# A change to a kernel

A Trainium2 kernel in raw Bass. Each change is traced through the code before it is run; then its result is given, and at the end why.

## The inputs

From the reference program:

~~~python
kernel_name = 'mk_xattn_ffn_d1_seqx_r2_2a8f8b'
~~~

The reference program's inputs, by name, type and shape:

~~~text
x: float32 [32, 256, 512]
ctx_1024: float32 [32, 256, 512]
mask_SxS2_bk0: bool [256, 256]
L0_xattn_wq: float32 [512, 512]
L0_xattn_bq: float32 [512]
L0_xattn_wk: float32 [512, 512]
L0_xattn_bk: float32 [512]
L0_xattn_wv: float32 [512, 512]
L0_xattn_bv: float32 [512]
L0_xattn_wo: float32 [512, 512]
L0_xattn_bo: float32 [512]
L0_ffn_w_gate: float32 [512, 8]
L0_ffn_c_fc: float32 [8, 512, 1536]
L0_ffn_c_proj: float32 [8, 768, 512]
~~~

## The kernel

This version passes the check below. Parts that the changes do not touch are left out, as marked.

~~~python
import concourse.bass as bass
from concourse import mybir
F32 = mybir.dt.float32
F32R = mybir.dt.float32r
BF16 = mybir.dt.bfloat16
I32 = mybir.dt.int32
U32 = mybir.dt.uint32
U8 = mybir.dt.uint8
ALU = mybir.AluOpType
ACT = mybir.ActivationFunctionType
X_AXIS = mybir.AxisListType.X
P = 128
BATCH, SEQ, D = 32, 256, 512
HEADS, DK = 16, 32
TILES = SEQ // P
DC = D // P
HPC = P // DK
TOKENS = BATCH * SEQ
EXPERTS, TOP_K, CAPACITY = 8, 2, 2048
DFF = 3 * D
GATE = DFF // 2
MC = GATE // P
SLOTS = CAPACITY // P
CHUNK = 512
CT = CHUNK // P
GROUPS = P // DK
QUARTERED = 16 * GROUPS * GROUPS
CHUNKS = CAPACITY // CHUNK
AHEAD = 2
PIECE = 2
PIECES = MC // PIECE
LN_EPS = 1e-5
MASKED = 1e9
OVER = float(1 << 20)
SCALE = float(DK) ** -0.5
RING = 8
PASSES = ((0, 0), (0, 1), (1, 0))
HALVES = 2
W_ORDER = (1, 0, 2, 3)
def need(eng, sem, value):
    if isinstance(value, int) and value <= 0:
        return
    eng.wait_ge(sem, value)
def is_step(n, number):
    return isinstance(n, int) and n == number
def settle(eng):
    eng.nop(nofuse=True)
def attention_block(nc, x, ctx_t, mask, w_attn, b_qk, b_v, b_o, w_gate, out, xn2_rows, table):
# ... lines 49 to 52 left out
    with ExitStack() as stack:
        def sb(name, shape, dt=F32):
            return stack.enter_context(nc.sbuf_tensor(name, shape, dt))
        def ps(name, shape):
            return stack.enter_context(nc.psum_tensor(name, shape, F32))
        def sem(name):
            return stack.enter_context(nc.semaphore(name))
# ... lines 60 to 70 left out
        ident = sb("ident", [P, P])
        before = sb("before", [P, P], BF16)
# ... lines 73 to 80 left out
        xt = [sb("xt_hi", [P, DC, SEQ], F32R), sb("xt_lo", [P, DC, SEQ], F32R)]
# ... lines 82 to 91 left out
        low = sb("low", [P, RING, TILES])
# ... lines 93 to 142 left out
        xt_hi_done = sem("xt_hi_done")
        xt_split = sem("xt_split")
# ... lines 145 to 191 left out
        STEPS = range(-2, BATCH + 3)
        def has(n):
            return 0 <= n < BATCH
        def load_c(eng, b):
            need(eng, ct_split, b * DC)
            settle(eng)
            eng.dma_start(cin[:, :, :], ctx_t[b]).then_inc(c_loaded, 16)
        def load_x(eng, b):
            need(eng, xn_ready, b - 1)
            need(eng, xbo_ready, (b - 1) * TILES)
            settle(eng)
            eng.dma_start(xin[:, b % 2, :, :], x_rows[b]).then_inc(x_loaded[b % 2], 16)
        with nc.Block() as block:
            @block.sync
            def _(sp):
                def load_w(i):
                    sp.dma_start(w_raw[i], w_attn[W_ORDER[i]]).then_inc(w_loaded[i], 16)
                def move(g):
                    need(sp, attended, g - 1)
                    if g == 0:
                        sp.wait_ge(w_split, 4)
                    for a in range(GROUPS):
                        settle(sp)
                        sp.wait_ge(turned, g // 2 * GROUPS + a + 1)
                        for j in range(GROUPS):
                            sp.dma_start(probs_m[a * DK:(a + 1) * DK, j, :],
                                         blocks[j * DK:(j + 1) * DK, a, :]).then_inc(moved, 16)
                load_x(sp, 0)
                load_c(sp, 0)
                load_w(0)
                sp.wait_ge(wg_cleared, 1)
                sp.dma_start(wg[:, :, 0:EXPERTS], w_gate).then_inc(setup_loaded, 16)
                sp.dma_start(bias_qk[:, :, :], b_qk).then_inc(setup_loaded, 16)
                sp.dma_start(bias_v[:, :], b_v).then_inc(setup_loaded, 16)
                sp.dma_start(bias_o[:, :], b_o).then_inc(setup_loaded, 16)
                sp.dma_start(mask_u8[:, :, :], mask.rearrange("(t p) k -> p t k", p=P)).then_inc(setup_loaded, 16)
                for i in range(1, 4):
                    load_w(i)
                sp.wait_ge(pool_const, 8)
                for e in range(EXPERTS):
                    sp.dma_start(table[e * CAPACITY:(e + 1) * CAPACITY, :].rearrange(
                        "(p s) r -> p s r", p=P), default_rec[:, :, :]).then_inc(defaults_stored, 16)
                sp.dma_start(out[TOKENS:TOKENS + P, :], zeros).then_inc(defaults_stored, 16)
                sp.dma_start(xn2_rows[TOKENS:TOKENS + P, :], zeros).then_inc(defaults_stored, 16)
                for g in range(0, BATCH * DC, 2):
                    move(g)
                sp.wait_ge(defaults_stored, 16 * (EXPERTS + 2))
                sp.wait_ge(x2_stored, 16 * BATCH)
                sp.wait_ge(xn2_stored, 16 * BATCH)
            @block.gpsimd
            def _(pool):
                nc.gpsimd.memset(wg[:, :, :], 0.0).then_inc(wg_cleared, 1)
                nc.gpsimd.memset(ident[:, :], 0.0).then_inc(pool_const, 1)
                nc.gpsimd.memset(before[:, :], 0.0).then_inc(pool_const, 1)
                nc.gpsimd.memset(zeros, 0.0).then_inc(pool_const, 1)
                nc.gpsimd.iota(default_rec[:, :, 0], pattern=[[0, SLOTS]], base=TOKENS,
                               channel_multiplier=1).then_inc(pool_const, 1)
                nc.gpsimd.iota(default_rec[:, :, 1], pattern=[[0, SLOTS]], base=0,
                               channel_multiplier=0).then_inc(pool_const, 1)
                nc.gpsimd.memset(half_pow[:, :], -0.5).then_inc(pool_const, 1)
                pool.wait_ge(pool_const, 6)
                nc.gpsimd.affine_select(out=ident[:, :], in_=ident[:, :], compare_op=ALU.not_equal, fill=1.0,
                                        base=0, pattern=[[-1, P]], channel_multiplier=1).then_inc(pool_const, 1)
                nc.gpsimd.affine_select(out=before[:, :], in_=before[:, :], compare_op=ALU.is_ge, fill=1.0,
                                        base=0, pattern=[[-1, P]], channel_multiplier=1).then_inc(pool_const, 1)
                nc.gpsimd.iota(expert_ids[:, :], pattern=[[1, EXPERTS]], base=0, channel_multiplier=0,
                               allow_small_or_imprecise_dtypes=True).then_inc(pool_const, 1)
                nc.gpsimd.iota(list_base[:, :, :], pattern=[[0, TILES], [CAPACITY, EXPERTS]], base=0,
                               channel_multiplier=0, allow_small_or_imprecise_dtypes=True).then_inc(pool_const, 1)
                nc.gpsimd.iota(tok_ids[:, :], pattern=[[P, TILES]], base=0, channel_multiplier=1,
                               allow_small_or_imprecise_dtypes=True).then_inc(pool_const, 1)
                nc.gpsimd.memset(sum_parts[:, :], 0.0).then_inc(sum_parts_ready, 1)
                for c in range(DC):
                    pool.wait_ge(sum_parts_ready, c + 1)
                    nc.gpsimd.affine_select(out=sum_parts[:, :], in_=sum_parts[:, :], compare_op=ALU.not_equal,
                                            fill=1.0, base=-c * DK, pattern=[[-1, EXPERTS]],
                                            channel_multiplier=1).then_inc(sum_parts_ready, 1)
                def records(b, i):
                    t, k = divmod(i, TOP_K)
                    pool.wait_ge(rec_ready, b + 1)
                    settle(pool)
                    nc.gpsimd.indirect_dma_start(
                        out=table[:, :],
                        out_offset=bass.IndirectOffsetOnAxis(ap=place_i[:, t, k:k + 1].bitcast(U32), axis=0),
                        in_=rec[:, t, k, :], in_offset=None, bounds_check=EXPERTS * CAPACITY - 1,
                        oob_is_err=False).then_inc(rec_stored, 16)
                def root(which, b, var_done, chain, rstd_done, used):
                    pool.wait_ge(var_done, b + 1)
                    need(pool, used, b)
                    settle(pool)
                    nc.gpsimd.tensor_scalar(shifted[:, which, :], moments[:, which, :, 1], LN_EPS, 0.0,
                                            ALU.add, ALU.add).then_inc(chain, 1)
                    pool.wait_ge(chain, b + 1)
                    nc.gpsimd.tensor_tensor(rstd[:, which, :], shifted[:, which, :], half_pow[:, :],
                                            ALU.pow).then_inc(rstd_done, 1)
                def split_c(b, c):
                    if c == 0:
                        pool.wait_ge(c_loaded, b * 16 + 16)
                        need(pool, v_full, TILES * (b - 1))
                        settle(pool)
                    nc.gpsimd.tensor_scalar(ct[0][:, b % 2, c, :], cin[:, c, :], 1.0, 1.0, ALU.mult,
                                            ALU.mult).then_inc(ct_hi_done, 1)
                    pool.wait_ge(ct_hi_done, b * DC + c + 1)
                    nc.gpsimd.tensor_tensor(ct[1][:, b % 2, c, :], cin[:, c, :],
                                            ct[0][:, b % 2, c, :].bitcast(F32),
                                            ALU.subtract).then_inc(ct_split, 1)
                def add_bias(b):
                    pool.wait_ge(x_loaded[b % 2], 16 * (b // 2 + 1))
                    if b == 0:
                        pool.wait_ge(setup_loaded, 80)
                        pool.wait_ge(defaults_stored, 16 * (EXPERTS + 2))
                    need(pool, x2_ready, b * TILES)
                    settle(pool)
                    for t in range(TILES):
                        nc.gpsimd.tensor_tensor(x_bo[:, t, :], xin[:, b % 2, t, :], bias_o[:, :],
                                                ALU.add).then_inc(xbo_ready, 1)
                def scale(g):
                    r = g % RING
                    pool.wait_ge(inverted, g + 1)
                    settle(pool)
                    for t in range(TILES):
                        last = nc.gpsimd.tensor_scalar(probs[:, r, t, :], probs[:, r, t, :],
                                                       row_inv[:, r, t:t + 1], 1.0, ALU.mult, ALU.mult)
                    last.then_inc(normed, 1)
# ... lines 316 to 343 left out
            def _(act):
                def weights_hi(i):
                    m = W_ORDER[i]
                    act.wait_ge(w_loaded[i], 16)
                    nc.scalar.activation(w_hi[:, m, :, :], w_raw[i], ACT.Copy,
                                         scale=1.0 if m else -SCALE).then_inc(w_hi_done, 1)
                def x_hi(b, t):
                    if t == 0:
                        need(act, q_full, b * 2)
                    act.wait_ge(xt_full, b * TILES + t + 1)
                    nc.scalar.copy(xt[0][:, :, t * P:(t + 1) * P], bank_a[:, :].rearrange(
                        "p (c i) -> p c i", c=DC)).then_inc(xt_hi_done, 1)
                def x2t_out(b, t):
                    if t == 0:
                        act.wait_ge(x2_stored, b * 16 + 16)
                    act.wait_ge(x2t_full, b * TILES + t + 1)
                    nc.scalar.copy(x2t[:, :, t * P:(t + 1) * P], bank_a[:, :].rearrange(
                        "p (c i) -> p c i", c=DC)).then_inc(x2t_ready, 1)
                def qk_out(which, b, half, bank):
                    act.wait_ge((q_full, k_full)[which], b * 2 + half + 1)
                    need(act, scored, (b - 1) * DC)
                    if b == 0:
                        act.wait_ge(dve_const, 4)
                        act.wait_ge(setup_loaded, 80)
                    for i in range(2):
                        m = half * 2 + i
                        nc.scalar.activation(qk[:, b % 2, which, m, :], bank[:, i * SEQ:(i + 1) * SEQ], ACT.Identity,
                                             bias=bias_qk[:, which, m:m + 1]).then_inc((q_ready, k_ready)[which], 1)
                def v_out(b, t):
                    act.wait_ge(v_full, b * TILES + t + 1)
                    if t == 0:
                        need(act, attended, (b - 1) * DC)
                    nc.scalar.copy(v[:, b % 2, t, :], (bank_b, bank_c)[t][:, :]).then_inc(v_ready, 1)
                def turned_out(g, r):
                    act.wait_ge(pe_turned, g // 2 * HPC + r + 1)
                    if r == 0:
                        need(act, attended, g - 1)
                    nc.scalar.copy(probs_t[:, r, :, :], scores_ps[r][:, :, :]).then_inc(pe_copied, 1)
                def attn_hi(g):
                    c = g % DC
                    act.wait_ge(attended, g // 2 * 2 + 2)
                    if c == 0:
                        need(act, wo_full, g // DC * TILES)
                    nc.scalar.activation(at[0][:, c, :], attn_ps[:, c % 2 * SEQ:(c % 2 + 1) * SEQ], ACT.Identity,
                                         bias=bias_v[:, c:c + 1]).then_inc(at_hi_done, 1)
                def exponents(g):
                    r = g % RING
                    act.wait_ge(masked, g + 1)
                    for t in range(TILES):
                        last = nc.scalar.activation(probs[:, r, t, :], probs[:, r, t, :],
                                                    ACT.Exp, scale=-1.0, bias=low[:, r, t:t + 1],
                                                    accum_out=row_sum[:, r, t:t + 1])
                    last.then_inc(exped, 1)
                def step(n):
# ... lines 398 to 433 left out
                    if late:
                        act.wait_ge(gate_full, n - 1)
                        need(act, logits_full, n - 2)
                        nc.scalar.copy(gate_parts[:, :], bank_a[:, 0:SEQ]).then_inc(gate_copied, 1)
                    if tail:
                        attn_hi(g - 2)
# ... lines 440 to 484 left out
            def _(dve):
                nc.vector.memset(ones[:, :], 1.0).then_inc(dve_const, 1)
                nc.vector.memset(members_before[:, :], 0.0).then_inc(dve_const, 1)
                ROUTE = 16
                def moments_of(which, b, source, chain, var_done):
                    for t in range(TILES):
                        nc.vector.bn_stats(stats[:, which, t, :], source[:, t, :]).then_inc(chain, 1)
                    dve.wait_ge(chain, (b + 1) * TILES)
                    settle(dve)
                    for t in range(TILES):
                        last = nc.vector.bn_aggr(moments[:, which, t, :], stats[:, which, t, :])
                    last.then_inc(var_done, 1)
                def normalise(which, source, dst, done):
                    for t in range(TILES):
                        last = nc.vector.tensor_scalar(dst[:, t, :], source[:, t, :], moments[:, which, t, 0:1],
                                                       rstd[:, which, t:t + 1], ALU.subtract, ALU.mult)
                    last.then_inc(done, 1)
                def normalise_x(b):
                    dve.wait_ge(ln1_rstd, b + 1)
                    need(dve, xt_full, b * TILES)
                    normalise(0, xin[:, b % 2], xn, xn_ready)
                def normalise_x2(b):
                    dve.wait_ge(ln2_rstd, b + 1)
                    need(dve, xn2_stored, b * 16)
                    need(dve, x2t_full, b * TILES)
                    normalise(1, x2, xn2, xn2_ready)
                def moments_x(b):
                    dve.wait_ge(x_loaded[b % 2], 16 * (b // 2 + 1))
                    settle(dve)
                    need(dve, xn_ready, b)
                    moments_of(0, b, xin[:, b % 2], ln1_step, ln1_var)
                def split_w(i):
                    m = W_ORDER[i]
                    dve.wait_ge(w_hi_done, i + 1)
                    nc.vector.scalar_tensor_tensor(w_lo[:, m, :, :], w_raw[i], 1.0 if m else -SCALE,
                                                   w_hi[:, m, :, :].bitcast(F32), ALU.mult,
                                                   ALU.subtract).then_inc(w_split, 1)
                def attn_lo(g):
                    c = g % DC
                    dve.wait_ge(at_hi_done, g // 2 * 2 + 2)
                    nc.vector.scalar_tensor_tensor(
                        at[1][:, c, :], attn_ps[:, c % 2 * SEQ:(c % 2 + 1) * SEQ], bias_v[:, c:c + 1],
                        at[0][:, c, :].bitcast(F32), ALU.add, ALU.subtract).then_inc(at_split, 1)
                def x_lo(b, t):
                    dve.wait_ge(xt_hi_done, b * TILES + t + 1)
                    nc.vector.tensor_tensor(xt[1][:, :, t * P:(t + 1) * P],
                                            bank_a[:, :].rearrange("p (c i) -> p c i", c=DC),
                                            xt[0][:, :, t * P:(t + 1) * P].bitcast(F32),
                                            ALU.subtract).then_inc(xt_split, 1)
                def mask_scores(g):
                    r = g % RING
# ... lines 536 to 548 left out
                def invert(g):
                    r = g % RING
                    dve.wait_ge(exped, g + 1)
                    nc.vector.reciprocal(row_inv[:, r, :], row_sum[:, r, :]).then_inc(inverted, 1)
                def turn(g, a):
                    dve.wait_ge(normed, (g + 1) * HPC)
                    if a == 0:
                        need(dve, moved, QUARTERED * (g // 2))
                    of = probs[:, g % 2 * HPC:g % 2 * HPC + HPC, :, :].rearrange("p h t k -> p (h t k)").rearrange(
                        "p (b a l) -> p b a l", a=GROUPS, l=DK)
                    nc.vector.transpose(blocks[:, a, :].rearrange("p (b l) -> p b l", l=DK),
                                        of[:, :, a, :]).then_inc(turned, 1)
                def x2_out(b, t):
                    dve.wait_ge(wo_full, b * TILES + t + 1)
                    if t == 0:
                        dve.wait_ge(xbo_ready, (b + 1) * TILES)
                        need(dve, logits_full, b)
                    nc.vector.tensor_tensor(x2[:, t, :], (bank_b, bank_c)[t][:, :], x_bo[:, t, :],
                                            ALU.add).then_inc(x2_ready, 1)
                def moments_x2(b):
                    dve.wait_ge(x2_ready, (b + 1) * TILES)
                    settle(dve)
                    need(dve, xn2_ready, b)
                    moments_of(1, b, x2, ln2_step, ln2_var)
                def logits_out(b):
                    dve.wait_ge(logits_full, b + 1)
                    need(dve, route_step, b * ROUTE)
                    nc.vector.tensor_copy(logits[:, :, :], bank_a[:, 0:TILES * EXPERTS].rearrange(
                        "p (t e) -> p t e", e=EXPERTS)).then_inc(logits_copied, 1)
                def route(b):
# ... lines 579 to 582 left out
                    for t in range(TILES):
                        nc.vector.max(top[:, t, :], logits[:, t, :]).then_inc(route_step, 1)
                    dve.wait_ge(route_step, base + 2)
                    settle(dve)
                    for t in range(TILES):
                        nc.vector.max_index(top_at[:, t, :], top[:, t, :],
                                            logits[:, t, :]).then_inc(route_step, 1)
                    nc.vector.tensor_tensor(fall[:, :, :], top[:, :, :],
                                            top[:, :, 0:1].to_broadcast([P, TILES, 8]),
                                            ALU.subtract).then_inc(fall_ready, 1)
                    dve.wait_ge(route_step, base + 4)
                    nc.vector.tensor_copy(top_id[:, :, :], top_at[:, :, 0:TOP_K]).then_inc(route_step, 1)
                    dve.wait_ge(route_step, base + 5)
                    for k in range(TOP_K):
                        nc.vector.tensor_tensor(
# ... lines 598 to 600 left out
                            ALU.is_equal).then_inc(route_step, 1)
                    dve.wait_ge(route_step, base + 7)
                    nc.vector.tensor_tensor(member[:, :, :], chosen[:, :, 0, :], chosen[:, :, 1, :],
                                            ALU.add).then_inc(member_ready, 1)
                def place_out(b):
                    dve.wait_ge(place_full, b + 1)
                    need(dve, rec_ready, b)
                    places = bank_a[:, 0:TILES * EXPERTS].rearrange("p (t e) -> p t e", e=EXPERTS)
                    nc.vector.tensor_scalar(over[:, :, :], places, float(CAPACITY), OVER, ALU.is_ge,
                                            ALU.mult).then_inc(route_step, 1)
                    nc.vector.tensor_tensor(place[:, :, :], places, list_base[:, :, :],
                                            ALU.add).then_inc(place_used, 1)
                def record(b):
# ... lines 614 to 618 left out
                    nc.vector.tensor_tensor(place[:, :, :], place[:, :, :], over[:, :, :],
                                            ALU.add).then_inc(route_step, 1)
                    dve.wait_ge(route_step, base + 1)
                    nc.vector.reciprocal(weight_inv[:, :], weight_sum[:, :]).then_inc(route_step, 1)
                    dve.wait_ge(route_step, base + 2)
                    for k in range(TOP_K):
                        last = nc.vector.tensor_tensor(place_k[:, :, k, :], chosen[:, :, k, :], place[:, :, :],
                                                       ALU.mult)
                    last.then_inc(place_step, 1)
                    dve.wait_ge(route_step, base + 3)
                    need(dve, rec_stored, b * 16 * TILES * TOP_K)
                    nc.vector.tensor_tensor(rec[:, :, :, 1].bitcast(F32), weight_exp[:, :, 0:TOP_K],
# ... lines 631 to 637 left out
                    dve.wait_ge(place_step, b * 2 + 2)
                    dve.wait_ge(route_step, base + 5)
                    nc.vector.tensor_copy(place_i[:, :, :], place_f[:, :, :]).then_inc(rec_ready, 1)
                    nc.vector.tensor_scalar(tok_ids[:, :], tok_ids[:, :], float(SEQ), None,
                                            ALU.add).then_inc(route_step, 1)
                    for t in range(TILES):
                        if t:
                            dve.wait_ge(route_step, base + 7)
                        nc.vector.tensor_tensor(members_before[:, :], members_before[:, :], member[:, t, :],
                                                ALU.add).then_inc(route_step, 1)
# ... lines 648 to 666 left out
                    def scores(g):
                        for r in range(HPC):
                            mask_scores(g * HPC + r)
                            if r >= 2:
                                invert(g * HPC + r - 2)
# ... lines 672 to 736 left out
            def _(pe):
                pe.wait_ge(pool_const, 11)
                def transposed(source, t, done):
                    for c in range(DC):
                        last = nc.tensor.transpose(bank_a[:, c * P:(c + 1) * P], source[:, t, c * P:(c + 1) * P],
                                                   ident[:, :])
                    last.then_inc(done, 1)
                def x_turn(b, t):
                    pe.wait_ge(xn_ready, b + 1)
                    if t:
                        pe.wait_ge(xt_split, b * TILES + 1)
                    else:
                        need(pe, logits_copied, b - 2)
                        need(pe, xt_split, b * TILES)
                    transposed(xn, t, xt_full)
                def x2_turn(b, t):
                    pe.wait_ge(xn2_ready, b + 1)
                    if t:
                        pe.wait_ge(x2t_ready, b * TILES + 1)
                    else:
                        need(pe, place_used, b)
                        if b == 0:
                            pe.wait_ge(xt_split, 3 * TILES)
                    transposed(xn2, t, x2t_full)
                def probs_turn(g, r):
                    if r == 0:
                        pe.wait_ge(normed, (g + 1) * HPC)
                    if g + 1 < BATCH * DC:
                        pe.wait_ge(masked, (g + 1) * HPC + r + 1)
                    for u in range(TILES):
                        for t in range(TILES):
                            last = nc.tensor.transpose(scores_ps[r][:, u, t * P:(t + 1) * P],
                                                       probs[:, (g * HPC + r) % RING, t, u * P:(u + 1) * P],
                                                       ident[:, :])
                    last.then_inc(pe_turned, 1)
                def columns(bank, i, m, matrix, rhs):
                    first = True
                    for c in range(DC):
                        for a, b in PASSES:
                            last = nc.tensor.matmul(bank[:, i * SEQ:(i + 1) * SEQ],
                                                    w_parts[a][:, matrix, c, m * P:(m + 1) * P], rhs[b][:, c, :],
                                                    start=first, stop=(c == DC - 1 and (a, b) == PASSES[-1]))
                            first = False
                    return last
                def rows(bank, matrix, lhs, t, done, half, split=None, base=0):
                    chunks = range(half * DC // HALVES, (half + 1) * DC // HALVES)
                    first = half == 0
                    for c in chunks:
                        if split is not None:
                            pe.wait_ge(split, base + c + 1)
                        for a, b in PASSES:
                            last = nc.tensor.matmul(bank[:, :], lhs[a][:, c, t * P:(t + 1) * P],
# ... lines 789 to 793 left out
                def attend(g):
# ... lines 795 to 798 left out
                    else:
                        pe.wait_ge(moved, QUARTERED * (g // 2 + 1))
                        need(pe, at_split, g)
                        of = probs_m[:, :, :].rearrange("p j (h t u l) -> p h u t j l", h=HPC, t=TILES, u=TILES)
# ... lines 803 to 823 left out
                def keys(b, m):
                    bank = (bank_b, bank_c)[m // 2]
                    if m == 0:
                        if b == 0:
                            pe.wait_ge(w_split, 1)
                        pe.wait_ge(ct_split, (b + 1) * DC)
                        need(pe, v_ready, (b - 1) * TILES + 1)
                    if m == 2:
                        need(pe, v_ready, b * TILES)
                    last = columns(bank, m % 2, m, 1, [part[:, b % 2, :, :] for part in ct])
                    if m % 2:
                        last.then_inc(k_full, 1)
                def queries(b, m):
                    bank = (bank_b, bank_c)[m // 2]
                    if m == 0:
                        if b == 0:
                            pe.wait_ge(w_split, 2)
                        pe.wait_ge(xt_split, (b + 1) * TILES)
                    if m % 2 == 0:
                        if b >= 2:
# ... lines 844 to 849 left out
                def values(b, t, half):
                    if half == 0:
                        if b == 0:
                            pe.wait_ge(w_split, 3)
                        if t == 0:
                            pe.wait_ge(ct_split, (b + 1) * DC)
                        pe.wait_ge(q_ready, b * DC + 2 * t + 2)
                    rows((bank_b, bank_c)[t], 2, [part[:, b % 2] for part in ct], t, v_full, half)
                def outputs(b, t, half):
                    if half == 0:
                        if b == 0 and t == 0:
                            pe.wait_ge(w_split, 4)
                        if has(b + 2):
                            pe.wait_ge(k_ready, (b + 2) * DC + 2 * t + 2)
                        elif has(b + 1):
                            pe.wait_ge(v_ready, (b + 1) * TILES + t + 1)
                        else:
                            pe.wait_ge(x2_ready, (b - 1) * TILES + t + 1)
                    rows((bank_b, bank_c)[t], 3, at, t, wo_full, half, at_split, b * DC)
                def gate(b):
                    if b == 0:
                        pe.wait_ge(setup_loaded, 80)
                        pe.wait_ge(dve_const, 6)
                    pe.wait_ge(x2t_ready, (b + 1) * TILES)
                    for c in range(DC):
                        last = nc.tensor.matmul(bank_a[c * DK:(c + 1) * DK, 0:SEQ], wg[:, c, :],
                                                x2t[:, c, :], start=True, stop=True)
                    last.then_inc(gate_full, 1)
                def gate_sum(b):
                    if b == 0:
                        pe.wait_ge(sum_parts_ready, DC + 1)
                    pe.wait_ge(gate_copied, b + 1)
                    for t in range(TILES):
                        last = nc.tensor.matmul(bank_a[:, t * EXPERTS:(t + 1) * EXPERTS],
                                                gate_parts[:, t * P:(t + 1) * P], sum_parts[:, :],
                                                start=True, stop=True)
                    last.then_inc(logits_full, 1)
                def places(b):
                    pe.wait_ge(member_ready, b + 1)
                    if has(b + 3):
                        pe.wait_ge(xt_split, (b + 4) * TILES)
                    need(pe, route_step, b * 16)
                    for t in range(TILES):
# ... lines 893 to 965 left out
def expert_block(nc, c_fc, c_proj, out, xn2_rows, table):
    from contextlib import ExitStack
    with ExitStack() as stack:
        def sb(name, shape, dt=F32):
            return stack.enter_context(nc.sbuf_tensor(name, shape, dt))
        def ps(name, shape):
            return stack.enter_context(nc.psum_tensor(name, shape, F32))
        def sem(name):
            return stack.enter_context(nc.semaphore(name))
        fc_raw = sb("fc_raw", [P, DC * 2, GATE])
        fc = [sb("fc_hi", [P, DC * 2, GATE], F32R), sb("fc_lo", [P, DC * 2, GATE], F32R)]
        pj_raw = sb("pj_raw", [P, MC, D])
        pj = [sb("pj_hi", [P, MC, D], F32R), sb("pj_lo", [P, MC, D], F32R)]
        lists = sb("lists", [P, EXPERTS, SLOTS, 2], I32)
        gather_ids = sb("gather_ids", [P, SLOTS, 2], I32)
        recs = sb("recs", [P, SLOTS, 2], I32)
        xg = sb("xg", [P, 2, CT, D])
        x_quarters = sb("x_quarters", [P, CT, GROUPS, P])
        x_turned = sb("x_turned", [P, CHUNK])
        xt = [sb("xe_hi", [P, 2, DC, CHUNK], F32R), sb("xe_lo", [P, 2, DC, CHUNK], F32R)]
        act_part = sb("act_part", [P, 2, CHUNK])
        hidden = sb("hidden", [P, 2, CHUNK])
        ht = [sb("ht_hi", [P, MC, CHUNK], F32R), sb("ht_lo", [P, MC, CHUNK], F32R)]
        y = sb("y", [P, CT, D])
        def x_turn(later, c):
            return (x_turned[:, :], hidden[:, 0, :], hidden[:, 1, :], act_part[:, 0, :])[0 if later else c]
        a_ps = [ps(f"a_ps{i}", [P, CHUNK]) for i in range(2)]
        g_ps = [ps(f"g_ps{i}", [P, CHUNK]) for i in range(2)]
        y_ps = [ps(f"y_ps{i}", [P, D]) for i in range(2)]
        lists_loaded = sem("lists_loaded")
        fc_loaded = [sem(f"fc_loaded{j}") for j in range(PIECES)]
        pj_loaded = sem("pj_loaded")
        fc_hi_done = sem("fc_hi_done")
        fc_split = sem("fc_split")
        pj_hi_done = sem("pj_hi_done")
        pj_split = sem("pj_split")
        ids_ready = sem("ids_ready")
        recs_ready = sem("recs_ready")
        gathered = [sem(f"gathered{i}") for i in range(2)]
        quartered = sem("quartered")
        x_turned_done = sem("x_turned_done")
        xt_hi_done = sem("xe_hi_done")
        xt_split = sem("xe_split")
        up_done = sem("up_done")
        silu_done = sem("silu_done")
        gated = sem("gated")
        ht_hi_done = sem("ht_hi_done")
        ht_split = sem("ht_split")
        down_done = sem("down_done")
        y_ready = sem("y_ready")
        added = sem("added")
        def experts(eng, expert):
            expert(0, False)
            with eng.Fori(1, EXPERTS - 1) as e:
                expert(e, False)
            expert(EXPERTS - 1, True)
        with nc.Block() as block:
            @block.sync
            def _(sp):
                sp.dma_start(lists[:, :, :, :], table.rearrange("(e p s) r -> p e s r", p=P, s=SLOTS)).then_inc(
                    lists_loaded, 16)
                def load_fc(e, j):
                    cols = slice(j * PIECE * P, (j + 1) * PIECE * P)
                    sp.dma_start(fc_raw[:, :, cols], c_fc[e].rearrange(
                        "p c (h i) -> p (c h) i", h=2)[:, :, cols]).then_inc(fc_loaded[j], 16)
                def quarter(q):
                    e, i = divmod(q, CHUNKS)
                    sp.wait_ge(gathered[i % 2], e * (8 * CT * CHUNKS) + 16 * CT * (i // 2 + 1))
                    need(sp, x_turned_done, q * DC)
                    settle(sp)
                    for j in range(GROUPS):
                        for a in range(GROUPS):
                            sp.dma_start(x_quarters[a * DK:(a + 1) * DK, :, j, :],
                                         xg[j * DK:(j + 1) * DK, i % 2, :, a * P:(a + 1) * P]).then_inc(quartered, 16)
                load_fc(0, 0)
                quarter(0)
                for j in range(1, PIECES):
                    load_fc(0, j)
                sp.dma_start(pj_raw[:, :, :], c_proj[0]).then_inc(pj_loaded, 16)
                for q in range(EXPERTS * CHUNKS - 1):
                    quarter(q + 1)
                    e, i = divmod(q, CHUNKS)
                    if e + 1 < EXPERTS:
                        if i < PIECES:
                            sp.wait_ge(fc_split, (e + 1) * MC)
                        else:
                            sp.wait_ge(pj_split, (e + 1) * MC)
                        sp.wait_ge(up_done, q * MC + MC // 2)
                        settle(sp)
                        if i < PIECES:
                            load_fc(e + 1, i)
                        else:
                            sp.dma_start(pj_raw[:, :, :], c_proj[e + 1]).then_inc(pj_loaded, 16)
            @block.gpsimd
            def _(pool):
                pool.wait_ge(lists_loaded, 16)
                def gather(q, e, i):
                    par = i % 2
                    rows = slice(i * CT, (i + 1) * CT)
                    if is_step(e, 0):
                        pass
                    elif i // 2:
                        pool.wait_ge(gathered[par], e * (8 * CT * CHUNKS))
                    else:
                        pool.wait_ge(gathered[par], e * (8 * CT * CHUNKS) - 16 * CT)
                    nc.gpsimd.tensor_copy(gather_ids[:, rows, :], lists[:, e, rows, :]).then_inc(ids_ready, 1)
                    pool.wait_ge(ids_ready, q + 1)
                    need(pool, quartered, (q - 1) * QUARTERED)
                    settle(pool)
                    for t in range(CT):
                        nc.gpsimd.indirect_dma_start(
                            out=xg[:, par, t, :], out_offset=None, in_=xn2_rows[:, :],
                            in_offset=bass.IndirectOffsetOnAxis(
                                ap=gather_ids[:, i * CT + t, 0:1].bitcast(U32), axis=0)).then_inc(gathered[par], 16)
                gather(0, 0, 0)
                gather(1, 0, 1)
                def expert(e, final):
                    for i in range(CHUNKS):
                        q = e * CHUNKS + i
                        if i < CHUNKS - AHEAD:
                            gather(q + AHEAD, e, i + AHEAD)
                        elif not final:
                            gather(q + AHEAD, e + 1, i + AHEAD - CHUNKS)
                        if i == 0:
                            need(pool, added, e * (16 * SLOTS))
                            settle(pool)
                            nc.gpsimd.tensor_copy(recs[:, :, :], lists[:, e, :, :]).then_inc(recs_ready, 1)
                            pool.wait_ge(recs_ready, e + 1)
                            settle(pool)
                        for t in range(CT):
                            need(pool, y_ready, q * CT + t + 1)
                            settle(pool)
                            need(pool, added, q * (16 * CT) + 16 * t)
                            settle(pool)
                            nc.gpsimd.indirect_dma_start(
                                out=out[:, :],
                                out_offset=bass.IndirectOffsetOnAxis(
                                    ap=recs[:, i * CT + t, 0:1].bitcast(U32), axis=0),
                                in_=y[:, t, :], in_offset=None, compute_op=ALU.add).then_inc(added, 16)
                experts(pool, expert)
                need(pool, added, 16 * EXPERTS * SLOTS)
            @block.scalar
            def _(act):
                def fc_hi(e, m):
                    act.wait_ge(fc_loaded[m // PIECE], e * 16 + 16)
                    need(act, up_done, e * (CHUNKS * MC) + (m + 1 - MC))
                    cols = slice(m * P, (m + 1) * P)
                    nc.scalar.copy(fc[0][:, :, cols], fc_raw[:, :, cols]).then_inc(fc_hi_done, 1)
                def pj_hi(e, k):
                    act.wait_ge(pj_loaded, e * 16 + 16)
                    need(act, down_done, e * SLOTS)
                    nc.scalar.copy(pj[0][:, k, :], pj_raw[:, k, :]).then_inc(pj_hi_done, 1)
                def turn(q, par, c):
                    need(act, up_done, (q - 1) * MC)
                    act.wait_ge(x_turned_done, q * DC + c + 1)
                    nc.scalar.copy(xt[0][:, par, c, :], x_turn(0 if is_step(q, 0) else 1, c)).then_inc(xt_hi_done, 1)
                fc_hi(0, 0)
                for c in range(DC):
                    turn(0, 0, c)
                for m in range(1, MC):
                    fc_hi(0, m)
                def expert(e, final):
                    for i in range(CHUNKS):
                        q = e * CHUNKS + i
                        for m in range(MC):
                            if i == 0:
                                pj_hi(e, m)
                            if m >= MC - DC and (i < CHUNKS - 1 or not final):
                                turn(q + 1, (i + 1) % 2, m - (MC - DC))
                            need(act, up_done, q * MC + m + 1)
                            need(act, gated, q * MC + m - 1)
                            nc.scalar.activation(act_part[:, m % 2, :], a_ps[m % 2][:, :],
                                                 ACT.Silu).then_inc(silu_done, 1)
                            need(act, gated, q * MC + m + 1)
                            need(act, down_done, q * CT)
                            nc.scalar.copy(ht[0][:, m, :], hidden[:, m % 2, :]).then_inc(ht_hi_done, 1)
                        for t in range(CT):
                            if i == CHUNKS - 1 and not final and t < MC // 2:
                                fc_hi(e + 1, 2 * t)
                                fc_hi(e + 1, 2 * t + 1)
                            need(act, down_done, q * CT + t + 1)
                            need(act, added, q * (16 * CT))
                            act.wait_ge(recs_ready, e + 1)
                            nc.scalar.activation(y[:, t, :], y_ps[t % 2][:, :], ACT.Copy,
                                                 scale=recs[:, i * CT + t, 1:2].bitcast(F32)).then_inc(y_ready, 1)
                experts(act, expert)
            @block.vector
            def _(dve):
                def low(dst, source, hi, done):
                    nc.vector.tensor_tensor(dst, source, hi.bitcast(F32), ALU.subtract).then_inc(done, 1)
                def fc_lo(e, m):
                    dve.wait_ge(fc_hi_done, e * MC + m + 1)
                    cols = slice(m * P, (m + 1) * P)
                    low(fc[1][:, :, cols], fc_raw[:, :, cols], fc[0][:, :, cols], fc_split)
                def turn(q, par, c):
                    if c == 0:
                        dve.wait_ge(quartered, q * QUARTERED + QUARTERED)
                    if not is_step(q, 0):
                        dve.wait_ge(xt_split, q * DC + c)
                    nc.vector.transpose(x_turn(0 if is_step(q, 0) else 1, c).rearrange("p (g l) -> p g l", l=DK),
                                        x_quarters[:, :, :, c * DK:(c + 1) * DK].rearrange(
                                            "p t j l -> p (t j) l")).then_inc(x_turned_done, 1)
                def turn_lo(q, par, c):
                    dve.wait_ge(xt_hi_done, q * DC + c + 1)
                    low(xt[1][:, par, c, :], x_turn(0 if is_step(q, 0) else 1, c), xt[0][:, par, c, :], xt_split)
                fc_lo(0, 0)
                for c in range(DC):
                    turn(0, 0, c)
                    if c:
                        turn_lo(0, 0, c - 1)
                turn_lo(0, 0, DC - 1)
                for m in range(1, MC):
                    fc_lo(0, m)
                def expert(e, final):
                    for i in range(CHUNKS):
                        q = e * CHUNKS + i
                        for m in range(MC):
                            if i == 0:
                                dve.wait_ge(pj_hi_done, e * MC + m + 1)
                                low(pj[1][:, m, :], pj_raw[:, m, :], pj[0][:, m, :], pj_split)
                            if m >= MC - DC and (i < CHUNKS - 1 or not final):
                                turn(q + 1, (i + 1) % 2, m - (MC - DC))
                            dve.wait_ge(silu_done, q * MC + m + 1)
                            nc.vector.tensor_tensor(hidden[:, m % 2, :], act_part[:, m % 2, :], g_ps[m % 2][:, :],
                                                    ALU.mult).then_inc(gated, 1)
                            dve.wait_ge(ht_hi_done, q * MC + m + 1)
                            low(ht[1][:, m, :], hidden[:, m % 2, :], ht[0][:, m, :], ht_split)
                            if m >= MC - DC and (i < CHUNKS - 1 or not final):
                                turn_lo(q + 1, (i + 1) % 2, m - (MC - DC))
                        if i == CHUNKS - 1 and not final:
                            for m in range(MC):
                                fc_lo(e + 1, m)
                experts(dve, expert)
            @block.tensor
            def _(pe):
                def expert(e, final):
                    for i in range(CHUNKS):
                        q = e * CHUNKS + i
                        need(pe, xt_split, q * DC + DC)
                        for m in range(MC):
                            if i == 0:
                                pe.wait_ge(fc_split, e * MC + m + 1)
                            need(pe, gated, q * MC + m - 1)
                            for bank, half in ((a_ps[m % 2], 0), (g_ps[m % 2], 1)):
                                first = True
                                for c in range(DC):
                                    for a, b in PASSES:
                                        last = nc.tensor.matmul(bank[:, :],
                                                                fc[a][:, c * 2 + half, m * P:(m + 1) * P],
                                                                xt[b][:, i % 2, c, :], start=first,
                                                                stop=(c == DC - 1 and (a, b) == PASSES[-1]))
                                        first = False
                            last.then_inc(up_done, 1)
                        if i == 0:
                            pe.wait_ge(pj_split, e * MC + MC)
                        for t in range(CT):
                            need(pe, y_ready, q * CT + t - 1)
                            first = True
                            for m in range(MC):
                                if t == 0:
                                    pe.wait_ge(ht_split, q * MC + m + 1)
                                for a, b in PASSES:
                                    last = nc.tensor.matmul(y_ps[t % 2][:, :], ht[a][:, m, t * P:(t + 1) * P],
                                                            pj[b][:, m, :], start=first,
                                                            stop=(m == MC - 1 and (a, b) == PASSES[-1]))
                                    first = False
                            last.then_inc(down_done, 1)
                experts(pe, expert)
def build(nc, x, ctx_t, mask, w_attn, b_qk, b_v, b_o, w_gate, c_fc, c_proj, out):
    xn2_rows = nc.dram_tensor("xn2_rows", [TOKENS + P, D], F32, kind="Internal").ap()
    table = nc.dram_tensor("table", [EXPERTS * CAPACITY, 2], I32, kind="Internal").ap()
    attention_block(nc, x, ctx_t, mask, w_attn, b_qk, b_v, b_o, w_gate, out, xn2_rows, table)
    expert_block(nc, c_fc, c_proj, out, xn2_rows, table)
def kernel(**inputs):
# ... lines 1240 to 1242 left out
    def rows_to_partitions(a, chunks):
        a = a.reshape(a.shape[:-2] + (chunks, P, a.shape[-1]))
        return np.ascontiguousarray(np.swapaxes(a, -3, -2))
    got = {k: np.asarray(a) for k, a in inputs.items()}
# ... lines 1247 to 1262 left out
    args = [nc.dram_tensor(f"in_{n}", a.shape, mybir.dt.from_np(a.dtype), kind="ExternalInput").ap()
            for n, a in arrays.items()]
    out = nc.dram_tensor("out", [TOKENS + P, D], F32, kind="ExternalOutput").ap()
# ... lines 1266 to 1269 left out
~~~

## The check

Each version is built for the chip and then run in the instruction-level simulator with its race detector on. The run must end, and the outputs must be finite and agree with the reference within bounds. A version can fail by a data race, a semaphore race, a deadlock, NaN or inf, wrong values, a read of memory that it has not written, or a refusal by the build. The simulator fills memory that was never written with NaN and refuses most reads of bytes that still belong to an earlier tile. The race detector takes semaphore waits and drains, with what follows from them, as order. Queue order serves between TensorE's matmuls and transposes, except in the row-tile case below; on another engine it does not order a compute instruction's write after an earlier compute instruction's read, whatever the distance. It also counts as data races, when nothing orders them, two engines on one PSUM bank and 32-partition quadrant, reads included; two matmuls from different row tiles of one tiling mode into one bank and quadrant; and two Pool instructions in which different Q7 cores both read or both write the same 16 partitions, the cores being counted from each operand's start partition. A wait on an engine's compute instruction covers its earlier compute instructions. Most reads of SBUF or PSUM bytes last written under another tensor's name are refused, padding included.

## Change 1, to the kernel above

~~~diff
--- before.py
+++ after.py
@@ -987,10 +987,10 @@
         hidden = sb("hidden", [P, 2, CHUNK])
         ht = [sb("ht_hi", [P, MC, CHUNK], F32R), sb("ht_lo", [P, MC, CHUNK], F32R)]
         y = sb("y", [P, CT, D])
-        def x_turn(later, c):
-            return (x_turned[:, :], hidden[:, 0, :], hidden[:, 1, :], act_part[:, 0, :])[0 if later else c]
+        ident = act_part[:, 0, 0:P]
         a_ps = [ps(f"a_ps{i}", [P, CHUNK]) for i in range(2)]
         g_ps = [ps(f"g_ps{i}", [P, CHUNK]) for i in range(2)]
+        first_ps = a_ps + g_ps
         y_ps = [ps(f"y_ps{i}", [P, D]) for i in range(2)]
         lists_loaded = sem("lists_loaded")
         fc_loaded = [sem(f"fc_loaded{j}") for j in range(PIECES)]
@@ -1003,6 +1003,8 @@
         recs_ready = sem("recs_ready")
         gathered = [sem(f"gathered{i}") for i in range(2)]
         quartered = sem("quartered")
+        ident_ready = sem("ident_ready")
+        first_turned = sem("first_turned")
         x_turned_done = sem("x_turned_done")
         xt_hi_done = sem("xe_hi_done")
         xt_split = sem("xe_split")
@@ -1031,14 +1033,15 @@
                 def quarter(q):
                     e, i = divmod(q, CHUNKS)
                     sp.wait_ge(gathered[i % 2], e * (8 * CT * CHUNKS) + 16 * CT * (i // 2 + 1))
-                    need(sp, x_turned_done, q * DC)
+                    need(sp, x_turned_done, (q - 1) * DC)
                     settle(sp)
                     for j in range(GROUPS):
                         for a in range(GROUPS):
                             sp.dma_start(x_quarters[a * DK:(a + 1) * DK, :, j, :],
                                          xg[j * DK:(j + 1) * DK, i % 2, :, a * P:(a + 1) * P]).then_inc(quartered, 16)
                 load_fc(0, 0)
-                quarter(0)
+                sp.wait_ge(gathered[0], 16 * CT)
+                settle(sp)
                 for j in range(1, PIECES):
                     load_fc(0, j)
                 sp.dma_start(pj_raw[:, :, :], c_proj[0]).then_inc(pj_loaded, 16)
@@ -1058,6 +1061,10 @@
                             sp.dma_start(pj_raw[:, :, :], c_proj[e + 1]).then_inc(pj_loaded, 16)
             @block.gpsimd
             def _(pool):
+                nc.gpsimd.memset(ident, 0.0).then_inc(ident_ready, 1)
+                pool.wait_ge(ident_ready, 1)
+                nc.gpsimd.affine_select(out=ident, in_=ident, compare_op=ALU.not_equal, fill=1.0,
+                                        base=0, pattern=[[-1, P]], channel_multiplier=1).then_inc(ident_ready, 1)
                 pool.wait_ge(lists_loaded, 16)
                 def gather(q, e, i):
                     par = i % 2
@@ -1070,7 +1077,9 @@
                         pool.wait_ge(gathered[par], e * (8 * CT * CHUNKS) - 16 * CT)
                     nc.gpsimd.tensor_copy(gather_ids[:, rows, :], lists[:, e, rows, :]).then_inc(ids_ready, 1)
                     pool.wait_ge(ids_ready, q + 1)
-                    need(pool, quartered, (q - 1) * QUARTERED)
+                    if is_step(q, 2):
+                        pool.wait_ge(first_turned, DC)
+                    need(pool, quartered, (q - 2) * QUARTERED)
                     settle(pool)
                     for t in range(CT):
                         nc.gpsimd.indirect_dma_start(
@@ -1117,11 +1126,14 @@
                     nc.scalar.copy(pj[0][:, k, :], pj_raw[:, k, :]).then_inc(pj_hi_done, 1)
                 def turn(q, par, c):
                     need(act, up_done, (q - 1) * MC)
-                    act.wait_ge(x_turned_done, q * DC + c + 1)
-                    nc.scalar.copy(xt[0][:, par, c, :], x_turn(0 if is_step(q, 0) else 1, c)).then_inc(xt_hi_done, 1)
+                    act.wait_ge(x_turned_done, (q - 1) * DC + c + 1)
+                    nc.scalar.copy(xt[0][:, par, c, :], x_turned[:, :]).then_inc(xt_hi_done, 1)
+                def first_turn(c):
+                    act.wait_ge(first_turned, c + 1)
+                    nc.scalar.copy(xt[0][:, 0, c, :], first_ps[c][:, :]).then_inc(xt_hi_done, 1)
                 fc_hi(0, 0)
                 for c in range(DC):
-                    turn(0, 0, c)
+                    first_turn(c)
                 for m in range(1, MC):
                     fc_hi(0, m)
                 def expert(e, final):
@@ -1159,21 +1171,20 @@
                     low(fc[1][:, :, cols], fc_raw[:, :, cols], fc[0][:, :, cols], fc_split)
                 def turn(q, par, c):
                     if c == 0:
-                        dve.wait_ge(quartered, q * QUARTERED + QUARTERED)
-                    if not is_step(q, 0):
-                        dve.wait_ge(xt_split, q * DC + c)
-                    nc.vector.transpose(x_turn(0 if is_step(q, 0) else 1, c).rearrange("p (g l) -> p g l", l=DK),
+                        dve.wait_ge(quartered, q * QUARTERED)
+                    dve.wait_ge(xt_split, q * DC + c)
+                    nc.vector.transpose(x_turned[:, :].rearrange("p (g l) -> p g l", l=DK),
                                         x_quarters[:, :, :, c * DK:(c + 1) * DK].rearrange(
                                             "p t j l -> p (t j) l")).then_inc(x_turned_done, 1)
                 def turn_lo(q, par, c):
                     dve.wait_ge(xt_hi_done, q * DC + c + 1)
-                    low(xt[1][:, par, c, :], x_turn(0 if is_step(q, 0) else 1, c), xt[0][:, par, c, :], xt_split)
+                    low(xt[1][:, par, c, :], x_turned[:, :], xt[0][:, par, c, :], xt_split)
+                def first_lo(c):
+                    dve.wait_ge(xt_hi_done, c + 1)
+                    low(xt[1][:, 0, c, :], first_ps[c][:, :], xt[0][:, 0, c, :], xt_split)
                 fc_lo(0, 0)
                 for c in range(DC):
-                    turn(0, 0, c)
-                    if c:
-                        turn_lo(0, 0, c - 1)
-                turn_lo(0, 0, DC - 1)
+                    first_lo(c)
                 for m in range(1, MC):
                     fc_lo(0, m)
                 def expert(e, final):
@@ -1198,6 +1209,13 @@
                 experts(dve, expert)
             @block.tensor
             def _(pe):
+                pe.wait_ge(ident_ready, 2)
+                pe.wait_ge(gathered[0], 16 * CT)
+                for c in range(DC):
+                    for t in range(CT):
+                        last = nc.tensor.transpose(first_ps[c][:, t * P:(t + 1) * P], xg[:, 0, t, :].rearrange(
+                            "p (a c l) -> p c a l", c=DC, l=DK)[:, c], ident)
+                    last.then_inc(first_turned, 1)
                 def expert(e, final):
                     for i in range(CHUNKS):
                         q = e * CHUNKS + i
~~~

### Trace

1. The hunks in order.
- Names: `x_turn` goes. `ident = act_part[:, 0, 0:P]` and `first_ps = a_ps + g_ps` (four banks) come.
- Semaphores `ident_ready` and `first_turned` are new.
- SP: `quarter` waits `x_turned_done` at `(q - 1) * DC`. `quarter(0)` becomes a wait `gathered[0] >= 64` and a settle.
- Pool: memset and affine_select build `ident`. `gather` waits `first_turned` for q = 2 and `quartered` at `(q - 2) * QUARTERED`.
- ACT: `turn` counts from q = 1 and reads `x_turned`. `first_turn(c)` reads `first_ps[c]`.
- DVE: `turn` and `turn_lo` use `x_turned` only. `first_lo(c)` reads `first_ps[c]`.
- PE: 16 transposes of `xg[:, 0]` into `first_ps`, with `first_turned` once per c.

2. Does the PE transpose give the same layout as the removed path? Formerly `x_quarters[a*32+p', t, j, w]` held `xg[j*32+p', t, a*128+w]`. The 32x32 transpose over `w = c*32+l` put that at partition a*32+l, column t*128+j*32+p'. Now `"p (a c l) -> p c a l"` with c=4, l=32 gives a=4, and `[:, c]` picks features a*128+c*32+l in the order (a, l). Transposed, feature a*128+c*32+l lands on partition a*32+l, and token p of tile t on column t*128+p. Both agree, so chunk 0 still matches the weight layout and the later chunks.

3. Who writes the identity before its read? Pool: `memset(ident, 0.0)` brings `ident_ready` to 1, `pool.wait_ge(ident_ready, 1)`, then affine_select brings it to 2; the parameters are those of the first block's `ident`. PE waits `ident_ready, 2`. The bytes carry the name `act_part` for both writer and reader, and the tile is F32 like `xg`.

4. Can ACT overwrite the identity while PE still reads it? The first writer of `act_part[:, 0, :]` is the Silu at q=0, m=0, behind `need(act, up_done, 1)`. That increment is on a PE matmul issued after all transposes, and a wait on it covers them. Ordered.

5. Is all of `xg[:, 0]` landed, and kept? PE waits `gathered[0] >= 64`, the sum of four gathers of 16. The next increments of `gathered[0]` come from gather 2, which waits `first_turned >= 4`, met only after PE passed its wait and finished reading. So 64 can be met only by the first four DMAs, and the overwrite of slot 0 follows the last read.

6. SP also waits `gathered[0] >= 64`, and gather 2 no longer depends on SP having passed. Is that a semaphore race? When gather 2 starts, all four first DMAs have already landed, so the wait cannot be met by a partial mixture. It is a monotone wait that may be overtaken. The earlier version has the like: Pool's `quartered >= 512` before gather 3 can be overtaken by quarter 2's increments, since that needs only gather 2 and `x_turned_done`. Its purpose here is merely to delay the later loads of fc and of `c_proj`. No race follows.

7. Shifted counts, by hand.
- quarter(1): `gathered[1] >= 64`; `need` with 0 is skipped, and `x_quarters` has no earlier reader. It brings `quartered` to 256.
- DVE turn(1, 0): `quartered >= 256`, `xt_split >= 4` (the four first_lo). It increments `x_turned_done` to 1; ACT turn(1, 0) waits 0+0+1 = 1. `xt_hi_done` goes 4 to 5, and turn_lo waits 1*4+0+1 = 5.
- quarter(2): `x_turned_done >= 4`, meaning turn(1) is complete.
- gather 3: `quartered >= 256`, so quarter 1 has read slot 1. gather 4 (e=1): 512, so quarter 2 has read slot 0.
- Middle, q=14: turn waits 14*256, the sum of quarters 1 to 14. Quarter 15 waits `x_turned_done >= 56`, turns 1 to 14, so it cannot feed that wait early.
- Last, q=31: turn waits 7936 = 31*256; gather 31 waits 29*256, quarters 1 to 29, same parity as 31.
All agree.

8. Inside the `Fori`, q is symbolic, so `is_step(q, 2)` is False. Gather 2 is issued only from `expert(0, False)` at i=0, with plain integers, so the wait is emitted where needed.

9. Is the single `x_turned` safe? turn(q, c) waits `xt_split >= q*4+c`, so turn_lo of the previous c is done; that one waited for ACT's copy through `xt_hi_done`. Both readers finish before the write. The same wait stood there for q >= 1; chunk 0 no longer uses the buffer. `hidden` is now first written by the gating product, before `ht_hi` reads it.

10. PSUM. PE writes bank `first_ps[c]` and increments after t=3, so all 512 columns are written. ACT waits `first_turned >= c+1`; DVE waits `xt_hi_done >= c+1`, after ACT has left that bank. PE goes on in bank c+1, another bank. The first up matmul into `a_ps[0]` waits `need(pe, xt_split, 4)`, so all four banks have been read. Between PE, ACT and DVE no bank is shared at once.

11. Operand legality. Fp32 transposes into fp32 PSUM are used by the first block too. The input has two free dims (4 by 32, step 128 and 1), 128 columns, all from partition 0; SBUF operands take a 4-D pattern by the Trainium skill's SBUF page. Whether the builder's transpose accepts a two-dim free pattern against a flat 128-column output is not printed; the skill does not say. ACT and DVE may read PSUM, and DVE has only one PSUM input. The output is F32R in SBUF, as before.

12. Deadlock at the start? Pool needs only `lists_loaded`. SP issues lists and `load_fc(0, 0)` before its wait. ACT and DVE handle fc piece 0, column 0, then wait on PE, which needs Pool only. SP's remaining loads follow gather 0. Gather 2 needs PE's transposes, which precede all matmuls. quarter(1) needs gather 1, issued before `expert`. No cycle.

13. First accesses of the block: Pool's memset now precedes `lists_loaded`, but SP's `lists` DMA already writes SBUF at the block's start with no wait, so the block boundary must order it against the first block.

14. Forecast: the shifted counts, the layout, the banks and the reuse of `act_part` all close. The riskiest new access is PE's read of `xg[:, 0]` against gather 2, closed by `pool.wait_ge(first_turned, DC)`. What remains is the builder's view of the two-dim transpose input. A pass is expected.

Verdict before the run: it passes the check (chance of passing: 82 in 100).

### Result

The version was refused by the build.

~~~text
AssertionError: matmul: the stationary operand (lhsT) lowers to [[4096, 128], [128, 4], [1, 32]], which must be a [K, M] pattern with exactly one free dimension (got 3 dims including the partition dim); slice or rearrange lhsT so its free dims merge (the compiler back end: "RHS AP can only have one free dimension")
  line 1284, in kernel: build(nc, *args, out)
  line 1256, in build: expert_block(nc, c_fc, c_proj, out, xn2_rows, table)
  line 1210, in expert_block: @block.tensor
  line 1216, in _: last = nc.tensor.transpose(first_ps[c][:, t * P:(t + 1) * P], xg[:, 0, t, :].rearrange(
~~~

## Trying a fix

The build refuses the stationary operand of the added transpose. A partition of `xg` holds 2 * 4 * 512 = 4096 elements, hence `[4096, 128]`; `"p (a c l) -> p c a l"` with `[:, c]` leaves a step of 128 with count 4 and a step of 1 with count 32. These two dims cannot merge, and lhsT may have only one free dim. Step 11 raised this as an open question, without settling it. A repair has to keep feature a*128+c*32+l on partition a*32+l. Four transposes per tile, each taking the 32 contiguous columns of one a and writing partitions a*32 to a*32+31, supply that without a staging buffer or a new semaphore. `gate` already places 32-column outputs so. No other printed matmul or transpose has such a stationary operand.

~~~diff
--- before.py
+++ after.py
@@ -1214,6 +1214,8 @@
                 for c in range(DC):
                     for t in range(CT):
-                        last = nc.tensor.transpose(first_ps[c][:, t * P:(t + 1) * P], xg[:, 0, t, :].rearrange(
-                            "p (a c l) -> p c a l", c=DC, l=DK)[:, c], ident)
+                        for a in range(GROUPS):
+                            last = nc.tensor.transpose(
+                                first_ps[c][a * DK:(a + 1) * DK, t * P:(t + 1) * P],
+                                xg[:, 0, t, a * P + c * DK:a * P + (c + 1) * DK], ident)
                     last.then_inc(first_turned, 1)
                 def expert(e, final):
~~~

Each stationary operand becomes `[[4096, 128], [1, 32]]`, one free dim. The four outputs fill the 128 partitions of a bank, and all 64 transposes use the full 128 rows, so no second row tile arises. `first_turned` still rises once per c, after the last of 16 transposes, so every count stands. The new risk is an fp32 transpose written to a column tile other than 0, which no printed line does; the likeness to `gate` outweighs it. Chance of passing: 86 in 100.

The patched version was refused by the build.

~~~text
DOES NOT COMPILE: (Matmult: I-30181)Source Kernel "kernel:"File "kernel.py",line 1217 [INTERNAL_ERROR] [NCC_IBIR151] PSUM partition on transpose matrix multiplication outputs must be 0, got partition 32 instead!
[cut]
~~~

### A second try, on top of the first

The first fault is gone: lhsT was accepted, and another limit of the same call now shows. The message, cut short, says that a transpose's output must start at PSUM partition 0 and that line 1217 has 32. The first patch brought this about: `first_ps[c][a * DK:(a + 1) * DK, ...]` starts at 32 for a = 1, and would at 64 and 96. The blocks still have to land there, with 32 contiguous stationary columns each. An ordinary matmul of the same slice against `ident` gives `lhsT.T @ ident`, the same turned block, and `gate` uses ordinary matmuls at `c * DK`. Staging the features in `x_quarters` would also do, but needs copies and further waits against quarter 1. The first block's printed transposes all start at partition 0.

~~~diff
--- before.py
+++ after.py
@@ -1215,7 +1215,8 @@
                     for t in range(CT):
                         for a in range(GROUPS):
-                            last = nc.tensor.transpose(
+                            last = nc.tensor.matmul(
                                 first_ps[c][a * DK:(a + 1) * DK, t * P:(t + 1) * P],
-                                xg[:, 0, t, a * P + c * DK:a * P + (c + 1) * DK], ident)
+                                xg[:, 0, t, a * P + c * DK:a * P + (c + 1) * DK], ident,
+                                start=True, stop=True)
                     last.then_inc(first_turned, 1)
                 def expert(e, final):
~~~

The operands and output partitions are those of the refused call, now in the form that `gate` uses, so the transpose limit no longer applies. Each block is one matmul; by the Trainium skill's PSUM page a later `start=True` in the quadrant clears bits and leaves earlier columns' data. Semaphore counts stand. The remaining risk is the rounding of an fp32 product with 1.0, likely small beside the bounds, or an undetected race behind the two refusals. Chance of passing: 86 in 100.

The patched version passed the check.

The pass confirms that ordinary matmuls into the four 32-partition blocks build, run without a reported race and keep the outputs within bounds; the patched version was not run on a chip. It does not show that the product with 1.0 is exact. The patch cures both refusals for the check and adds no wait. It gives up the transpose mode: 64 matmuls stand where the change had 16 transposes. No further printed place needs mending.

## Why change 1 failed

The first of two build rules refused change 1; the second refused only the first patch. A stationary operand has exactly one free dim; the data of a transpose falls under this rule, because by the Trainium skill's TensorE page the transpose computes `out = in.T @ identity` and a matmul `lhsT.T @ rhs`. An fp32 transpose's output starts at PSUM partition 0, while an ordinary fp32 matmul may start at another quadrant. Both limits come from the messages. Before the change, chunk 0 was reordered by the DMAs of `quarter(0)` and turned by VectorE, so neither rule applied.

On a chip. The build refuses this version, so no program exists and nothing reaches a chip.

The trace in hindsight. Step 11 fell short, and the pass that step 14 forecast did not come. Step 11 saw the two free dims, leaned on a general 4-D operand pattern and left acceptance open. It never asked which matmul operand the transposed data becomes, so it did not look for a limit of the stationary operand apart from the general one.

The printed transposes in the first block hinted at it: `source[:, t, c * P:(c + 1) * P]` and `probs[:, (g * HPC + r) % RING, t, u * P:(u + 1) * P]` are each one run of 128. Step 11 likened the new transposes to those by dtype and not by pattern. The same lines start their outputs at partition 0, the likeness that the first patch gave up.

Step 14 named the doubt but ranked `xg` against gather 2 as the riskier access. The layout of step 2 and the counts of step 7 hold, and the patched version rests on both.

To carry over. When a rearranged view becomes the `lhsT` of a matmul or the data of a TensorE transpose, treat it as the stationary operand: write out its [step, count] pairs and check that the free dims merge into one. If they do not, the build refuses it, however legal the view is for a copy on ScalarE or VectorE. When the transpose is cut into blocks instead, check the start partition of each output too: an ordinary fp32 matmul of a 32-column block against the identity may start at partition 32, 64 or 96, and an fp32 transpose may not.
